# A change to a kernel

A Trainium2 kernel in raw Bass. Each change is traced through the code before it is run; then its result is given, and at the end why.

## The inputs

From the reference program:

~~~python
kernel_name = 'mk_recurrent_d1_jaxref_r4_1a1044'
_drawn_inputs = setup_inputs
def setup_inputs(seed: int=0):
    np.random.seed(seed)
    _w = jnp.asarray
    def _L0_attn_setup():
        import jax, jax.numpy as jnp
        import numpy as np
        BASE_THETA = 0.5
        K_DOP = 0.2
        K_NOR = 0.15
        K_SERO = 0.1
        DIM = 256
        key = jax.random.key(seed)
        ks = jax.random.split(key, 9)
        scale = 1.0 / np.sqrt(DIM)
        x = jax.random.normal(ks[0], (2, 512, DIM), dtype=jnp.float32)
        Wq = jax.random.normal(ks[1], (DIM, DIM), dtype=jnp.float32) * scale
        bq = jnp.zeros((DIM,), dtype=jnp.float32)
        Wk = jax.random.normal(ks[2], (DIM, DIM), dtype=jnp.float32) * scale
        bk = jnp.zeros((DIM,), dtype=jnp.float32)
        Wv = jax.random.normal(ks[3], (DIM, DIM), dtype=jnp.float32) * scale
        bv = jnp.zeros((DIM,), dtype=jnp.float32)
        Wo = jax.random.normal(ks[4], (DIM, DIM), dtype=jnp.float32) * scale
        bo = jnp.zeros((DIM,), dtype=jnp.float32)
        return {'x': x, 'Wq': Wq, 'bq': bq, 'Wk': Wk, 'bk': bk, 'Wv': Wv, 'bv': bv, 'Wo': Wo, 'bo': bo}
    _L0_attn_in = _L0_attn_setup()
    def _L0_ffn_setup():
        import jax, jax.numpy as jnp
        import numpy as np
        B, S, D, E, H = (4, 512, 256, 8, 1024)
        key = jax.random.key(seed)
        ks = jax.random.split(key, 7)
        scale_d = 1.0 / np.sqrt(D)
        scale_h = 1.0 / np.sqrt(H)
        return {'x': jax.random.normal(ks[0], (B, S, D), dtype=jnp.float32), 'Wr': jax.random.uniform(ks[1], (D, E), jnp.float32, -scale_d, scale_d), 'br': jnp.zeros((E,), jnp.float32), 'W1': jax.random.uniform(ks[2], (E, D, H), jnp.float32, -scale_d, scale_d), 'b1': jax.random.uniform(ks[3], (E, H), jnp.float32, -scale_d, scale_d), 'W2': jax.random.uniform(ks[4], (E, H, D), jnp.float32, -scale_h, scale_h), 'b2': jax.random.uniform(ks[5], (E, D), jnp.float32, -scale_h, scale_h)}
    _L0_ffn_in = _L0_ffn_setup()
    _d = {'L0_attn_x': _L0_attn_in['x'], 'L0_attn_Wq': _L0_attn_in['Wq'], 'L0_attn_bq': _L0_attn_in['bq'], 'L0_attn_Wk': _L0_attn_in['Wk'], 'L0_attn_bk': _L0_attn_in['bk'], 'L0_attn_Wv': _L0_attn_in['Wv'], 'L0_attn_bv': _L0_attn_in['bv'], 'L0_attn_Wo': _L0_attn_in['Wo'], 'L0_attn_bo': _L0_attn_in['bo'], 'L0_ffn_Wr': _L0_ffn_in['Wr'], 'L0_ffn_br': _L0_ffn_in['br'], 'L0_ffn_W1': _L0_ffn_in['W1'], 'L0_ffn_b1': _L0_ffn_in['b1'], 'L0_ffn_W2': _L0_ffn_in['W2'], 'L0_ffn_b2': _L0_ffn_in['b2']}
    _x0 = _d['L0_attn_x']
    _d['L0_attn_x'] = jax.random.normal(jax.random.fold_in(jax.random.key(seed), 1), (4, 1024, 256), dtype=_x0.dtype)
    del _x0
    return _d
def setup_inputs(seed=0):
    import zlib
    import numpy as np
    out = dict(_drawn_inputs(seed))
    spreads = {'L0_attn_bq': (0.0, 0.8),
     'L0_attn_bk': (0.0, 0.8),
     'L0_attn_bv': (0.0, 0.8),
     'L0_attn_bo': (0.0, 0.8),
     'L0_ffn_br': (0.0, 0.612)}
    factors = {'L0_attn_Wq': 4.104,
     'L0_attn_Wk': 3.927,
     'L0_attn_Wv': 3.808,
     'L0_attn_Wo': 3.193,
     'L0_ffn_Wr': 3.069,
     'L0_ffn_W1': 3.018,
     'L0_ffn_b1': 8.0,
     'L0_ffn_W2': 2.841,
     'L0_ffn_b2': 8.0}
    for name, (base, spread) in spreads.items():
        noise = np.random.default_rng([zlib.crc32(name.encode()), seed]).standard_normal(out[name].shape)
        drawn = base * np.exp(spread * noise) if base else spread * noise
        out[name] = jnp.asarray(drawn.astype(out[name].dtype))
    for name, factor in factors.items():
        out[name] = (out[name] * factor).astype(out[name].dtype)
    return out
~~~

## The kernel

This version passes the check below. Parts that the changes do not touch are left out, as marked.

~~~python
from contextlib import ExitStack
import concourse.bass as bass
from concourse import mybir
P = 128
F32 = mybir.dt.float32
F32R = mybir.dt.float32r
I32 = mybir.dt.int32
ALU = mybir.AluOpType
ACT = mybir.ActivationFunctionType
X = mybir.AxisListType.X
LN_EPS = 1e-5
BASE_THETA, K_SIGMOID, K_TANH, K_RELU = 0.5, 0.2, 0.15, 0.1
def block_attention_moe(nc, x, Wq, bq, Wk, bk, Wv, bv, Wo, bo, Wr, br, W1, b1, W2, b2, out):
    B, S, D = x.shape
    E, _, H = W1.shape
    DC = D // P
    HC = H // P
    TPB = S // P
    NT = B * TPB
    UNIT = 2 * P
    MAX_UNITS = NT // 2 + E - 1
    HALF = S // 2
# ... lines 23 to 26 left out
    PAD = 48
# ... lines 28 to 36 left out
    with ExitStack() as ctx:
        def sb(name, shape, dt=F32):
            return ctx.enter_context(nc.sbuf_tensor(name, shape, dt))
        def sem(name):
            return ctx.enter_context(nc.semaphore(name))
        def view(stack, name, shape, dt=F32):
            return stack.enter_context(nc.sbuf_tensor(name, shape, dt))
        ps = ctx.enter_context(nc.psum_tensor("ps", [P, 8, 512], F32))
        ident = sb("ident", [P, P])
        before = sb("before", [P, P])
        before_r, ones_r = sb("before_r", [P, P], F32R), sb("ones_r", [P, P], F32R)
        ones = sb("ones", [P, P])
        zeros = sb("zeros", [P, 1])
        warm = sb("warm", [P, 4])
# ... lines 51 to 57 stand in the diff
        attn_const = sb("attn_const", [P, D])
        M_hi, M_lo = sb("M_hi", [P, DC, D], F32R), sb("M_lo", [P, DC, D], F32R)
        G_hi, G_lo = sb("G_hi", [P, DC, D], F32R), sb("G_lo", [P, DC, D], F32R)
        R_parts = sb("R_parts", [P, DC, PAD], F32R)
        small_w = sb("small_w", [P, DC, PAD])
# ... lines 63 to 70 left out
        xnT_hi, xnT_lo = [sb("xnT_hi", [P, DC, S], F32R)], [sb("xnT_lo", [P, DC, S], F32R)]
# ... lines 72 to 87 left out
        with ExitStack() as second:
            for kept, name in ((xnT_hi, "xnT_hi_2"), (xnT_lo, "xnT_lo_2"), (u_hi, "u_hi_2"), (u_lo, "u_lo_2")):
                kept.append(view(second, name, [P, DC, S], F32R))
# ... lines 91 to 95 left out
        with ExitStack() as ends:
            g_tile, x_tile = view(ends, "g_tile", [P, RING, D]), view(ends, "x_tile", [P, RING, D])
        w1_raw_odd, w2_raw_odd = sb("w1_raw_odd", [P, DC, H]), sb("w2_raw_odd", [P, HC, D])
# ... lines 99 to 107 stand in the diff
            hidT_h, hidT_l = view(experts, "hidT_h", [P, HC, UNIT], F32R), view(experts, "hidT_l", [P, HC, UNIT], F32R)
        theta = sb("theta", [P, 2, S])
        tanh_s, relu_s = sb("tanh_s", [P, S]), sb("relu_s", [P, S])
        pT_hi = [sb(f"pT_hi{i}", [P, TPB, P], F32R) for i in range(2)]
        pT_lo = [sb(f"pT_lo{i}", [P, TPB, P], F32R) for i in range(2)]
        with ExitStack() as late:
            half_s = view(late, "half_s", [P, 2, D])
        with ExitStack() as moe_rows:
            y_sb, g_sb = view(moe_rows, "y_sb", [P, 2, D]), view(moe_rows, "g_sb", [P, 2, D])
            row = view(moe_rows, "row", [P, 2, D])
# ... lines 118 to 129 left out
        column_i, column, lane = sb("column_i", [P, NT], I32), sb("column", [P, NT]), sb("lane", [P, NT])
        x0_in = [sem("x0_in0"), sem("x0_in1")]
        x_in = [None] + [sem(f"x_in{b}") for b in range(1, B)]
        small_in, wqk_in, wo_in, wv_in, router_in = (sem("small_in"), sem("wqk_in"), sem("wo_in"), sem("wv_in"),
                                                     sem("router_in"))
# ... lines 135 to 145 stand in the diff
        var_ready, std_ready, scales_ready = sem("var_ready"), sem("std_ready"), sem("scales_ready")
        xn_act, xn_dve, xn_pool = sem("xn_act"), sem("xn_dve"), sem("xn_pool")
        lnT_done, lnT_hi, lnT_lo = sem("lnT_done"), sem("lnT_hi"), sem("lnT_lo")
# ... lines 149 to 166 left out
        u_done, u_high, u_ready = sem("u_done"), sem("u_high"), sem("u_ready")
# ... lines 168 to 178 left out
        chunked = lambda w: w.rearrange("(c p) n -> p c n", p=P)
        pair_of = lambda bank: bank.rearrange("p (i d) -> p i d", d=D)
        blocks_of = lambda bank: bank.rearrange("p (c n) -> p c n", n=P)
# ... lines 182 to 188 stand in the diff
        V_BANKS = [[0, 1, 2, 3], [4, 5, 4, 5], [7, 7, 7, 7], [7, 7, 7, 7]]
        def u_job(b, q):
            if b == 0:
                return q % 2, q // 2, U_BANKS[b][q]
            return q // 2, q % 2, U_BANKS[b][q]
# ... lines 194 to 231 left out
        def _(sp):
            def load_x(first, count, done):
                sp.dma_start(xn_all[:, first:first + count, :],
# ... lines 235 to 243 stand in the diff
                sp.dma_start(raw_of(e)[0][:, :, :], W1[e].rearrange("(c p) n -> p c n", p=P)
                             ).then_inc(w1_in[place_of(e)], 16)
            def load_w2(e):
# ... lines 247 to 251 left out
            def store_xn(b):
                sp.dma_start(xn_rows[b * S:(b + 1) * S, :].rearrange("(i p) d -> p i d", p=P),
                             xn_all[:, b * TPB:(b + 1) * TPB, :]).then_inc(xn_out, 16)
# ... lines 255 to 262 stand in the diff
                sp.wait_ge(xn_pool, i + 3)
                store_xn(b)
                if i < 2:
# ... lines 266 to 271 left out
            def load_b2(e):
                sp.dma_start(b2_all[e % 2][:, :], b2[e:e + 1, :].to_broadcast([P, D])).then_inc(b2_in, 16)
            def load_turned(b):
                sp.wait_ge(lnT_lo, 4 + DC * (b - 1))
# ... lines 276 to 328 left out
        def _(pool):
# ... lines 330 to 347 left out
            def normalize(tiles):
                for i in tiles:
                    last = nc.gpsimd.tensor_scalar(xn_all[:, i, :], xn_all[:, i, :], rstd[:, i:i + 1],
                                                   shift[:, i:i + 1], ALU.mult, ALU.add)
                last.then_inc(xn_pool, 1)
# ... lines 353 to 358 left out
            def low_w2(e):
                for i, piece in enumerate(halves(w2_hi[0])):
                    pool.wait_ge(w2_high, e * 2 + i + 1)
                    nc.gpsimd.tensor_tensor(w2_lo[e % 2][:, piece, :], raw_of(e)[1][:, piece, :],
                                            w2_hi[e % 2][:, piece, :].bitcast(F32), ALU.subtract
                                            ).then_inc(w2_split, 1)
            pool.wait_ge(scales_ready, 1)
            normalize(range(3, 4))
            pool.wait_ge(scales_ready, 2)
# ... lines 368 to 373 stand in the diff
            low_w1(0)
            low_w2(0)
            pool.wait_ge(masks_ready, 6)
# ... lines 377 to 379 left out
            for q in range(4):
                for i in range(q * TPB, (q + 1) * TPB):
                    last = nc.gpsimd.tensor_scalar(token_at[:, i, :], column_id[:, :], column[:, i:i + 1],
                                                   token_id[:, i:i + 1], ALU.is_equal, ALU.mult)
# ... lines 384 to 405 left out
            for p, n in enumerate(COMBINED):
# ... lines 407 to 418 left out
                nc.gpsimd.tensor_tensor(g_tile[:, spot, :], half, g_tile[:, spot, :], ALU.mult).then_inc(scaled, 1)
                pool.wait_ge(scaled, p + 1)
                pool.wait_ge(xt_in[spot], turn * 16)
                nc.gpsimd.tensor_tensor(g_tile[:, spot, :], g_tile[:, spot, :], x_tile[:, spot, :], ALU.add
# ... lines 423 to 428 stand in the diff
            act.dma_start(wo_raw[:, :, :], chunked(Wo)).then_inc(wo_in, 16)
# ... lines 430 to 436 stand in the diff
                act.wait_ge(var_ready, group + 1)
                nc.scalar.activation(std[:, tiles], std[:, tiles], ACT.Sqrt).then_inc(std_ready, 1)
            def normalize(tiles):
                for i in tiles:
# ... lines 441 to 448 stand in the diff
                    act.wait_ge(kept_out, 16)
                    act.wait_ge(logits_done, 3)
                kept = passing_xT if i < 2 else own_xT
                nc.scalar.activation(kept[:, q % 2, (q // 2) * HALF:(q // 2 + 1) * HALF], ps[:, TURN_BANKS[q], :],
                                     ACT.Copy).then_inc(turned_kept, 1)
            def high_u(b, q):
                act.wait_ge(u_done, b * 4 + q + 1)
                m, h, bank = u_job(b, q)
                nc.scalar.activation(u_hi[place_of_batch(b)][:, m, h * HALF:(h + 1) * HALF], ps[:, bank, :], ACT.Identity,
                                     bias=r_col[:, m:m + 1]).then_inc(u_high, 1)
# ... lines 459 to 462 left out
            def high_xT(b, chunks=range(DC)):
# ... lines 464 to 471 left out
                for k in chunks:
                    nc.scalar.activation(xnT_hi[place_of_batch(b)][:, k, :], own_xT[:, k, :], ACT.Copy
                                         ).then_inc(lnT_hi, 1)
            def high_w1(landed, par, raw, pieces):
                act.wait_ge(landed[0], landed[1] * 16)
                for cols in HIDDEN_HALVES[pieces]:
                    nc.scalar.activation(w1_hi[par][:, :, cols], raw[:, :, cols], ACT.Copy).then_inc(w1_high, 1)
            def high_w2(landed, par, raw, pieces):
                act.wait_ge(landed[0], landed[1] * 16)
                for piece in halves(raw)[pieces]:
                    nc.scalar.activation(w2_hi[par][:, piece, :], raw[:, piece, :], ACT.Copy).then_inc(w2_high, 1)
            both = slice(0, 2)
            def acts(n, h):
                j = n % TPB
                bank, cols = ps[:, S_BANK + 2 * (j % 2) + h, :], slice(h * HALF, (h + 1) * HALF)
                act.wait_ge(scores_done, n * 2 + h + 1)
                nc.scalar.activation(theta[:, j % 2, cols], bank, ACT.Tanh, bias=c_half[:, n:n + 1], scale=0.5)
                nc.scalar.activation(tanh_s[:, cols], bank, ACT.Tanh, bias=c_all[:, n:n + 1]).then_inc(tanhs_done, 1)
                nc.scalar.activation(relu_s[:, cols], bank, ACT.Relu, bias=c_all[:, n:n + 1], scale=KR
                                     ).then_inc(acts_done, 1)
            def exps(n):
                j = n % TPB
                act.wait_ge(theta_done, n + 1)
                for h in range(2):
                    part = theta[:, j % 2, h * HALF:(h + 1) * HALF]
                    nc.scalar.activation(part, part, ACT.Exp, bias=neg_max[:, j % 2, 1:2], scale=-1.0
                                         ).then_inc(exp_done, 1)
            def transposed_high(n):
                if n in ROUTING:
                    act.wait_ge(pT_done, n * 2 + 1)
                    nc.scalar.activation(pT_hi[n % 2][:, 0:TPB // 2, :], blocks_of(pT_bank(n, 0)), ACT.Copy
                                         ).then_inc(pT_hi0, 1)
                act.wait_ge(pT_done, n * 2 + 2)
                nc.scalar.activation(pT_hi[n % 2][:, TPB // 2:, :], blocks_of(pT_bank(n, 1)), ACT.Copy
# ... lines 506 to 512 stand in the diff
                                     ACT.Copy).then_inc(lnT_hi, 1)
            square_root(0, slice(0, 4))
            act.wait_ge(scales_ready, 1)
# ... lines 516 to 537 stand in the diff
            for q in range(2, 4):
                keep_turned(0, q)
            for h in range(2):
                acts(1, h)
            nc.scalar.activation(warm[:, 2:3], zeros[:, 0:1], ACT.Sqrt)
            square_root(3, slice(TPB, 3 * TPB))
# ... lines 544 to 575 left out
            def row_high(u):
                act.wait_ge(rowT_done, u + 1)
                nc.scalar.activation(rowT_h[:, :, :], ps[:, ROW_BANK, :].rearrange("p (c n) -> p c n", c=DC),
                                     ACT.Copy).then_inc(rowT_hi, 1)
# ... lines 580 to 589 left out
            def gelus_half(u, par):
                act.wait_ge(hid_done, u * 4 + 1)
                act.wait_ge(hidT_ready, u * 4 + 1)
                nc.scalar.activation(hid[:, 0, :], ps[:, HID_BANK, :], ACT.Copy).then_inc(act_kept, 1)
# ... lines 594 to 603 left out
                for s in range(2, 4):
                    nc.scalar.activation(hidT_h[:, 2 * s:2 * s + 2, 0:P], half_gelus(s), ACT.Copy).then_inc(gelu_done, 1)
            def gate(u):
                act.wait_ge(y_biased, u + 1)
                act.wait_ge(g_stored, u * 16 + 16)
                nc.scalar.activation(g_sb[:, :, :], y_sb[:, :, :], ACT.Tanh, scale=0.5).then_inc(y_tanh, 1)
# ... lines 610 to 613 left out
            def pick_b1(e):
                nc.scalar.activation(b1_now[:, e % 2, :], b1_cols[:, e * HC:(e + 1) * HC], ACT.Copy).then_inc(b1_picked, 1)
# ... lines 616 to 706 left out
        def _(pe):
            mm = nc.tensor.matmul
            def product(dst, a_hi, a_lo, b_hi, b_lo, first, last):
                mm(dst, a_hi, b_hi, start=first, stop=False)
                mm(dst, a_hi, b_lo, start=False, stop=False)
                return mm(dst, a_lo, b_hi, start=False, stop=last)
# ... lines 713 to 733 stand in the diff
                                               xn_all[:, i0 + i, k * P:(k + 1) * P], ident[:, :])
# ... lines 735 to 753 stand in the diff
                for k in range(DC):
                    if b == 0 and q % 2 == 0:
                        pe.wait_ge(lnT_lo, q + k + 1)
                    rows, cols = slice(m * P, (m + 1) * P), slice(h * HALF, (h + 1) * HALF)
                    last = product(ps[:, bank, :], M_hi[:, k, rows], M_lo[:, k, rows],
                                   xnT_hi[at][:, k, cols], xnT_lo[at][:, k, cols], k == 0, k == DC - 1)
                    if k == DC - 1:
# ... lines 761 to 770 stand in the diff
                    cols = slice((2 * q + i) * P, (2 * q + i + 1) * P)
                    for k in range(DC):
                        last = product(bank[:, i * D:(i + 1) * D], xnT_hi[at][:, k, cols], xnT_lo[at][:, k, cols],
# ... lines 774 to 778 left out
            def scores(n, turned_batch=None):
                j, at = n % TPB, place_of_batch(n // TPB)
                for h in range(2):
                    for k in range(DC):
                        rows, cols = slice(j * P, (j + 1) * P), slice(h * HALF, (h + 1) * HALF)
# ... lines 784 to 843 left out
            def route(i, t):
                kept = passing_xT if i < 2 else own_xT
# ... lines 846 to 852 left out
            def route_0(t):
                if t == 0:
                    pe.wait_ge(R_ready, 1)
                if t == 4:
                    pe.wait_ge(c_ready, 1)
                for k in range(DC):
                    cols = slice(t * P, (t + 1) * P)
                    bank = ps[:, 6, t * PAD:(t + 1) * PAD]
                    mm(bank, xnT_hi[0][:, k, cols], R_parts[:, k, :],
                       start=k == 0, stop=False)
                    last = mm(bank, xnT_lo[0][:, k, cols], R_parts[:, k, :],
# ... lines 864 to 878 stand in the diff
                                               wo_raw[:, fc, ec * P:(ec + 1) * P], ident[:, :])
            last.then_inc(woT_done, 1)
            u_product(0, 2, [0, 1])
            u_product(0, 3, [2, 3])
            pe.wait_ge(u_ready, 2)
# ... lines 884 to 890 stand in the diff
                    last = mm(ps[:, 7, m * D:(m + 1) * D], wv_raw[:, ec, m * P:(m + 1) * P], woT[:, ec, :],
                              start=ec == 0, stop=ec == DC - 1)
                    if m == DC - 1 and ec == DC - 1:
# ... lines 894 to 901 stand in the diff
            transposes(0)
            pe.wait_ge(G_ready, 1)
            for q in range(4):
# ... lines 905 to 937 left out
            pe.wait_ge(lnT_lo, 4 + DC)
# ... lines 939 to 952 left out
            def turn_rows(u):
                pe.wait_ge(row_in, u * 32 + 32)
                for k in range(DC):
                    for a in range(2):
                        first = (2 * k + a) * P
# ... lines 958 to 960 left out
            def hidden(u, par, split):
                pe.wait_ge(rowT_ready, u + 1)
                for c in range(HC):
# ... lines 964 to 966 left out
                    bank = ps[:, HID_BANK + c // 2, c % 2 * UNIT:(c % 2 + 1) * UNIT]
# ... lines 968 to 972 left out
            def tile_out(a, par, c):
                rows = slice(a * P, (a + 1) * P)
# ... lines 975 to 1032 left out
            def job(n):
                kind, b, q = next_job(n)
                if kind == "u":
                    if q:
                        pe.wait_ge(u_ready, b * 4 + q)
                    else:
                        pe.wait_ge(lnT_lo, 4 + DC * b)
# ... lines 1040 to 1095 left out
        def _(dve):
            v = nc.vector
            steps = [0]
            def step(ins):
                steps[0] += 1
                ins.then_inc(dve_step, 1)
                dve.wait_ge(dve_step, steps[0])
# ... lines 1103 to 1106 left out
            def row_statistics(tiles):
                for i in tiles:
                    last = v.bn_stats(stats[:, i, :], xn_all[:, i, :])
                return last
            def variances(first, stop):
                now = slice(first, stop)
                for i in range(first, stop):
                    last = v.bn_aggr(mean_var[:, i, :], stats[:, i, :])
                step(last)
                v.tensor_scalar(std[:, now], mean_var[:, now, 1], LN_EPS, None, ALU.add).then_inc(var_ready, 1)
            def scales(group, first, stop):
                now = slice(first, stop)
                dve.wait_ge(std_ready, group + 1)
                step(v.reciprocal(rstd[:, now], std[:, now]))
                v.scalar_tensor_tensor(shift[:, now], mean_var[:, now, 0], -1.0, rstd[:, now], ALU.mult, ALU.mult
                                       ).then_inc(scales_ready, 1)
            def low_xT_0(q):
                cols = slice((q // 2) * HALF, (q // 2 + 1) * HALF)
                dve.wait_ge(lnT_hi, q + 1)
                v.tensor_tensor(xnT_lo[0][:, q % 2, cols], ps[:, q, :], xnT_hi[0][:, q % 2, cols].bitcast(F32),
                                ALU.subtract).then_inc(lnT_lo, 1)
            def low_xT(b, chunks=range(DC)):
                at = place_of_batch(b)
                for k in chunks:
                    dve.wait_ge(lnT_hi, 4 + DC * (b - 1) + k + 1)
                    v.tensor_tensor(xnT_lo[at][:, k, :], own_xT[:, k, :], xnT_hi[at][:, k, :].bitcast(F32),
                                    ALU.subtract).then_inc(lnT_lo, 1)
            def low_u(b, q):
                dve.wait_ge(u_high, b * 4 + q + 1)
                m, h, bank = u_job(b, q)
                cols = slice(h * HALF, (h + 1) * HALF)
                v.scalar_tensor_tensor(u_lo[place_of_batch(b)][:, m, cols], ps[:, bank, :], r_col[:, m:m + 1],
                                       u_hi[place_of_batch(b)][:, m, cols].bitcast(F32), ALU.add, ALU.subtract).then_inc(u_ready, 1)
            def low_v(b, q):
                dve.wait_ge(v_high, b * 4 + q + 1)
                v.tensor_tensor(v_lo[place_of_batch(b)][:, 2 * q:2 * q + 2, 0:D], pair_of(ps[:, V_BANKS[b][q], :]),
                                v_hi[place_of_batch(b)][:, 2 * q:2 * q + 2, 0:D].bitcast(F32), ALU.subtract).then_inc(v_ready, 1)
            def score_offsets(cols, source):
                step(v.tensor_scalar(c_all[:, cols], source, kappa[:, 0:1], None, ALU.add))
                v.tensor_scalar(c_half[:, cols], c_all[:, cols], 0.5, None, ALU.mult).then_inc(c_ready, 1)
            def thetas(n, halves=range(2)):
                j = n % TPB
                for h in halves:
                    cols = slice(h * HALF, (h + 1) * HALF)
                    part = theta[:, j % 2, cols]
                    dve.wait_ge(tanhs_done, n * 2 + h + 1)
                    v.scalar_tensor_tensor(part, tanh_s[:, cols], KT, part, ALU.mult, ALU.add).then_inc(mixed, 1)
                    dve.wait_ge(mixed, n * 3 + 2 * h + 1)
                    dve.wait_ge(acts_done, n * 2 + h + 1)
                    least = neg_max[:, j % 2, h:h + 1]
                    ins = v.tensor_tensor_reduce(out=part, in0=part, in1=relu_s[:, cols], scale=-KA,
                                                 scalar=3.0e38 if h == 0 else neg_max[:, j % 2, 0:1],
                                                 op0=ALU.add, op1=ALU.min, accum_out=least)
                    ins.then_inc(mixed if h == 0 else theta_done, 1)
                    if h == 0 and len(halves) == 2:
                        dve.wait_ge(mixed, n * 3 + 2)
            def transposed_parts(n):
                dve.wait_ge(pT_done, n * 2 + 1)
                bank = [blocks_of(pT_bank(n, h)) for h in range(2)]
                hi, lo = pT_hi[n % 2], pT_lo[n % 2]
                if n not in ROUTING:
                    v.tensor_copy(hi[:, 0:4, :], bank[0]).then_inc(pT_hi0, 1)
                dve.wait_ge(pT_hi0, n + 1)
                v.tensor_tensor(lo[:, 0:4, :], bank[0], hi[:, 0:4, :].bitcast(F32), ALU.subtract).then_inc(pT_ready, 1)
                dve.wait_ge(pT_hi1, n + 1)
                v.tensor_tensor(lo[:, 4:8, :], bank[1], hi[:, 4:8, :].bitcast(F32), ALU.subtract).then_inc(pT_ready, 1)
            def finish(n):
                dve.wait_ge(pv_done, n + 1)
                bank = o_bank(n)
                v.reciprocal(rden[:, n % 2:n % 2 + 1], bank[:, D:D + 1]).then_inc(rden_ready, 1)
# ... lines 1177 to 1184 left out
                v.scalar_tensor_tensor(half, bank[:, 0:D], rden[:, n % 2:n % 2 + 1], attn_const[:, :],
                                       ALU.mult, ALU.add).then_inc(half_s_ready, 1)
# ... lines 1187 to 1194 left out
            v.memset(R_parts[:, :, 2 * SM:PAD].bitcast(F32), 0.0)
            step(v.memset(small_w[:, :, E + 1:PAD], 0.0))
            step(v.memset(keep_scan[:, :, 0:1], 0.0))
            def normalize(tiles):
                for i in tiles:
                    last = v.tensor_scalar(xn_all[:, i, :], xn_all[:, i, :], rstd[:, i:i + 1], shift[:, i:i + 1],
                                           ALU.mult, ALU.add)
# ... lines 1202 to 1214 stand in the diff
            scales(0, 0, 4)
# ... lines 1216 to 1241 stand in the diff
            for q in range(2, 4):
# ... lines 1243 to 1251 stand in the diff
            logits_0 = padded(ps[:, 6, 0:TPB * PAD])
            def score_offsets_0(tiles):
                step(v.tensor_scalar(c_all[:, tiles], logits_0[:, tiles, E], kappa[:, 0:1], None, ALU.add))
                step(v.tensor_tensor(c_all[:, tiles], logits_0[:, tiles, SM + E], c_all[:, tiles], ALU.add))
                v.tensor_scalar(c_half[:, tiles], c_all[:, tiles], 0.5, None, ALU.mult).then_inc(c_ready, 1)
            dve.wait_ge(logits_done, 1)
            score_offsets_0(slice(0, 4))
# ... lines 1259 to 1266 stand in the diff
                step(v.tensor_tensor(by_token(logits[:, :, tiles]), source[:, :, 0:E], over_rows(count), ALU.add))
            def assign(b):
                now, after = slice(b * TPB, (b + 1) * TPB), slice(b * TPB + 1, (b + 1) * TPB + 1)
                step(v.tensor_reduce(best[:, now], by_token(logits[:, :, now]), X, ALU.max))
                step(v.tensor_tensor(tagged[:, :, now], logits[:, :, now], over_experts(best[:, now], TPB), ALU.is_ge))
                step(v.scalar_tensor_tensor(tagged[:, :, now], tagged[:, :, now], float(-E), expert_key[:, :, now],
                                            ALU.mult, ALU.add))
                step(v.tensor_reduce(tag_all[:, now], by_token(tagged[:, :, now]), X, ALU.min))
                step(v.tensor_tensor(onehot[:, :, after], tagged[:, :, now], over_experts(tag_all[:, now], TPB),
                                     ALU.is_equal))
            def take_turned(i):
                b = TURNED[i]
                dve.wait_ge(logits_done, 3 + i)
                now = slice(b * TPB, (b + 1) * TPB)
# ... lines 1281 to 1290 stand in the diff
                                 logits_0[:, :, SM:SM + E], ALU.add))
            score_offsets_0(slice(4, TPB))
# ... lines 1293 to 1299 stand in the diff
            thetas(1)
            scales(3, TPB, 3 * TPB)
            transposed_parts(0)
# ... lines 1303 to 1348 left out
            v.tensor_scalar(column[:, :], column_i[:, :], 1.0, None, ALU.mult).then_inc(slot_g_ready, 1)
# ... lines 1350 to 1385 left out
            def row_low(u):
                dve.wait_ge(rowT_hi, u + 1)
                v.tensor_tensor(rowT_l[:, :, :], ps[:, ROW_BANK, :].rearrange("p (c n) -> p c n", c=DC),
                                rowT_h[:, :, :].bitcast(F32), ALU.subtract).then_inc(rowT_ready, 1)
# ... lines 1390 to 1423 left out
            def first_unit_of(u, full, e, par):
# ... lines 1425 to 1431 left out
                for i, cols in enumerate(HIDDEN_HALVES):
                    dve.wait_ge(w1_high, e * 2 + i + 3)
                    v.tensor_tensor(w1_lo[other][:, :, cols], raw[:, :, cols],
                                    w1_hi[other][:, :, cols].bitcast(F32), ALU.subtract).then_inc(w1_split, 1)
# ... lines 1436 to 1440 left out
            def low_w2(e, other, i):
# ... lines 1442 to 1444 left out
                v.tensor_tensor(w2_lo[other][:, piece, :], raw[:, piece, :],
                                w2_hi[other][:, piece, :].bitcast(F32), ALU.subtract).then_inc(w2_split, 1)
# ... lines 1447 to 1529 left out
            v.tensor_tensor(offset, g_last, attn_const[:, :], ALU.mult).then_inc(last_offset, 1)
            dve.wait_ge(last_offset, 1)
            dve.wait_ge(xt_in[n % RING], (n // RING + 1) * 16)
            v.tensor_tensor(x_last, x_last, offset, ALU.add).then_inc(last_added, 1)
# ... lines 1534 to 1540 left out
            v.tensor_tensor(g_last, g_last, x_last, ALU.add).then_inc(last_ready, 1)
# ... lines 1542 to 1559 left out
~~~

## The check

Each version is built for the chip and then run in the instruction-level simulator with its race detector on. The run must end, and the outputs must be finite and agree with the reference within bounds. A version can fail by a data race, a semaphore race, a deadlock, NaN or inf, wrong values, a read of memory that it has not written, or a refusal by the build. The simulator fills memory that was never written with NaN and refuses most reads of bytes that still belong to an earlier tile.

## Change 1, to the kernel above

~~~diff
--- before.py
+++ after.py
@@ -51,7 +51,7 @@
         bias_rows = sb("bias_rows", [3 * DC, P])
         bias_cols = sb("bias_cols", [P, 3 * DC])
         BQ, BK, BV = 0, DC, 2 * DC
-        bo_row = sb("bo_row", [1, D])
+        bo_all = sb("bo_all", [P, D])
         br_all = sb("br_all", [P, E])
         kappa = sb("kappa", [P, 1])
         r_col = sb("r_col", [P, DC])
@@ -99,9 +99,10 @@
         with ExitStack() as constants:
             view(constants, "batch_0_scores", [P, 4 * S])
             wq_raw, wv_raw = view(constants, "wq_raw", [P, DC, D]), view(constants, "wv_raw", [P, DC, D])
-            wk_raw = view(constants, "wk_raw", [P, DC, D])
+            wk_raw = view(constants, "wk_raw", [P, DC, D + 1])
             wo_raw, woT = view(constants, "wo_raw", [P, DC, D]), view(constants, "woT", [P, DC, D])
-            bq_wide, bv_wide = view(constants, "bq_wide", [P, DC, P]), view(constants, "bv_wide", [P, DC, P])
+            bv_wide = view(constants, "bv_wide", [P, DC, P])
+            bq_all, bk_all = view(constants, "bq_all", [P, D]), view(constants, "bk_all", [P, D])
         with ExitStack() as experts:
             w1_raw_even = view(experts, "w1_raw_even", [P, DC, H])
             w2_raw_even = view(experts, "w2_raw_even", [P, HC, D])
@@ -135,11 +136,11 @@
         masks_ready, pool_step, dve_step = sem("masks_ready"), sem("pool_step"), sem("dve_step")
         zeros_ready, b1_rows_in, tail_filled = sem("zeros_ready"), sem("b1_rows_in"), sem("tail_filled")
         passed = sem("passed")
-        biasT_done, bias_kept, M_done, r_done, offsets_done, woT_done = (
-            sem("biasT_done"), sem("bias_kept"), sem("M_done"), sem("r_done"), sem("offsets_done"), sem("woT_done"))
+        biasT_done, bias_kept, M_done, r_done, woT_done = (
+            sem("biasT_done"), sem("bias_kept"), sem("M_done"), sem("r_done"), sem("woT_done"))
+        pairs_in, bo_in, bo_halved = sem("pairs_in"), sem("bo_in"), sem("bo_halved")
         bv_ready = sem("bv_ready")
-        woT_kept, wide_ready, G_done, const_done = (sem("woT_kept"), sem("wide_ready"), sem("G_done"),
-                                                    sem("const_done"))
+        woT_kept, G_done, const_done = sem("woT_kept"), sem("G_done"), sem("const_done")
         M_high, M_ready, r_ready, R_ready, G_high, G_ready, const_kept = (
             sem("M_high"), sem("M_ready"), sem("r_ready"), sem("R_ready"), sem("G_high"), sem("G_ready"),
             sem("const_kept"))
@@ -182,7 +183,7 @@
         padded = lambda columns: columns.rearrange("p (c n) -> p c n", n=PAD)
         S_BANK, PT_BANK, O_BANK = 0, 4, 6
         TURN_BANKS = [7, 6, 7, 6]
-        BIAS_COL, R_COL, KAPPA_COL, KEY_COL = D, D + 3 * DC, 0, PAD
+        BIAS_COL, R_COL, M_BANK = D, D + 3 * DC, 2
         B1_COL = 2 * P
         HID_BANK, Y_BANK, ROW_BANK = 2, 6, 7
         U_BANKS = [[4, 5, 2, 3], [1, 2, 3, 0], [7, 7, 7, 7], [7, 7, 7, 7]]
@@ -235,9 +236,9 @@
                              x_rows[first * P:(first + count) * P, :].rearrange("(i p) d -> p i d", p=P)
                              ).then_inc(done, 16)
             load_x(0, 4, x0_in[0])
-            sp.dma_start(wk_raw[:, :, :], chunked(Wk)).then_inc(wqk_in, 16)
-            for first, src in ((BQ, bq), (BK, bk), (BV, bv)):
-                sp.dma_start(bias_rows[first:first + DC, :], src.rearrange("(c p) -> c p", p=P)).then_inc(small_in, 16)
+            sp.dma_start(wk_raw[:, :, 0:D], chunked(Wk)).then_inc(wqk_in, 16)
+            for kept, src in ((bq_all, bq), (bk_all, bk)):
+                sp.dma_start(kept[:, :], src.rearrange("(a d) -> a d", a=1).to_broadcast([P, D])).then_inc(pairs_in, 16)
             for b in TURNED:
                 load_x(b * TPB, TPB, x_in[b])
             def load_w1(e):
@@ -255,8 +256,8 @@
             def store_turned(i):
                 sp.wait_ge(turned_kept, 4 * (i + 1))
                 sp.dma_start(kept_xT[TURNED[i]], flat_xT(passing_xT)).then_inc(kept_out, 16)
-            sp.wait_ge(xn_act, 1)
-            sp.wait_ge(xn_dve, 2)
+            sp.wait_ge(xn_act, 2)
+            sp.wait_ge(xn_dve, 1)
             sp.wait_ge(xn_pool, 2)
             store_xn(0)
             for i, b in enumerate(TURNED):
@@ -368,6 +369,8 @@
             normalize(range(6, TPB))
             pool.wait_ge(scales_ready, 3)
             normalize(range(3 * TPB, 4 * TPB))
+            pool.wait_ge(bo_in, 16)
+            nc.gpsimd.tensor_scalar(bo_all[:, :], bo_all[:, :], 0.5, 0.0, ALU.mult, ALU.add).then_inc(bo_halved, 1)
             pool.wait_ge(scales_ready, 4)
             normalize(range(2 * TPB, 3 * TPB))
             normalize(range(TPB, 2 * TPB))
@@ -423,6 +426,8 @@
                                         ).then_inc(out_ready, 1)
         @block.scalar
         def _(act):
+            for first, src in ((BQ, bq), (BK, bk), (BV, bv)):
+                act.dma_start(bias_rows[first:first + DC, :], src.rearrange("(c p) -> c p", p=P)).then_inc(small_in, 16)
             act.dma_start(wq_raw[:, :, :], chunked(Wq)).then_inc(wqk_in, 16)
             act.dma_start(xn_all[:, 4:TPB, :], x_rows[4 * P:S, :].rearrange("(i p) d -> p i d", p=P)
                           ).then_inc(x0_in[1], 16)
@@ -430,7 +435,7 @@
             act.dma_start(wv_raw[:, :, :], chunked(Wv)).then_inc(wv_in, 16)
             act.dma_start(small_w[:, :, 0:E], chunked(Wr)).then_inc(router_in, 16)
             act.dma_start(br_all[:, :], br.rearrange("(a e) -> a e", a=1).to_broadcast([P, E])).then_inc(router_in, 16)
-            act.dma_start(bo_row[:, :], bo.rearrange("(a d) -> a d", a=1)).then_inc(router_in, 16)
+            act.dma_start(bo_all[:, :], bo.rearrange("(a d) -> a d", a=1).to_broadcast([P, D])).then_inc(bo_in, 16)
             act.wait_ge(zeros_ready, 1)
             nc.scalar.activation(warm[:, 0:1], zeros[:, 0:1], ACT.Sqrt)
             def square_root(group, tiles):
@@ -441,8 +446,6 @@
                     last = nc.scalar.activation(xn_all[:, i, :], xn_all[:, i, :], ACT.Identity,
                                                 scale=rstd[:, i:i + 1], bias=shift[:, i:i + 1])
                 last.then_inc(xn_act, 1)
-            def batch_tiles(b):
-                return slice(b * TPB, (b + 1) * TPB)
             def keep_turned(i, q):
                 act.wait_ge(turned, i * 4 + q + 1)
                 if i == 1 and q == 0:
@@ -506,7 +509,7 @@
                                      ).then_inc(pT_hi1, 1)
             def high_M(m):
                 act.wait_ge(M_done, m + 1)
-                nc.scalar.activation(M_hi[:, m, :], ps[:, 4 + m, 0:D], ACT.Copy).then_inc(M_high, 1)
+                nc.scalar.activation(M_hi[:, m, :], ps[:, M_BANK + m, 0:D], ACT.Copy).then_inc(M_high, 1)
             def high_xT_0(q):
                 act.wait_ge(lnT_done, q + 1)
                 nc.scalar.activation(xnT_hi[0][:, q % 2, (q // 2) * HALF:(q // 2 + 1) * HALF], ps[:, q, :],
@@ -516,22 +519,31 @@
             normalize(range(2))
             for m in range(DC):
                 high_M(m)
+            high_xT_0(0)
+            square_root(1, slice(4, TPB))
+            high_xT_0(1)
+            act.wait_ge(scales_ready, 2)
+            normalize(range(4, 6))
+            for q in range(2, 4):
+                high_xT_0(q)
+            act.wait_ge(r_ready, 1)
             for q in range(2):
-                high_xT_0(q)
-            square_root(1, slice(4, TPB))
-            act.wait_ge(r_ready, 1)
-            high_u(0, 0)
-            high_xT_0(2)
-            high_xT_0(3)
-            for q in range(1, 4):
                 high_u(0, q)
-            square_root(2, batch_tiles(3))
+            nc.scalar.activation(bv_wide[:, :, :], bias_cols[:, BV:BV + DC].rearrange("p (c n) -> p c n", n=1
+                                                                                      ).to_broadcast([P, DC, P]),
+                                 ACT.Copy).then_inc(bv_ready, 1)
+            act.wait_ge(woT_done, 1)
+            nc.scalar.activation(woT[:, :, :], ps[:, 7, :].rearrange("p (c f) -> p c f", c=DC), ACT.Copy
+                                 ).then_inc(woT_kept, 1)
+            for q in range(2, 4):
+                high_u(0, q)
+            square_root(2, slice(3 * TPB, 4 * TPB))
             nc.scalar.activation(warm[:, 1:2], zeros[:, 0:1], ACT.Exp)
             act.wait_ge(c_ready, 1)
-            acts(0, 0)
+            for h in range(2):
+                acts(0, h)
             act.wait_ge(G_done, 1)
             nc.scalar.activation(G_hi[:, :, :], pair_of(ps[:, 7, :]), ACT.Copy).then_inc(G_high, 1)
-            acts(0, 1)
             for q in range(2):
                 keep_turned(0, q)
             exps(0)
@@ -713,21 +725,22 @@
             pe.wait_ge(masks_ready, 1)
             for _ in range(8):
                 mm(ps[:, 3, 0:P], ident[:, :], ident[:, :], start=True, stop=True)
-            pe.wait_ge(wqk_in, 16 * 2)
-            for m in range(DC):
-                for ec in range(DC):
-                    last = mm(ps[:, 4 + m, 0:D], wq_raw[:, ec, m * P:(m + 1) * P], wk_raw[:, ec, :],
-                              start=ec == 0, stop=ec == DC - 1)
-                last.then_inc(M_done, 1)
             pe.wait_ge(small_in, 16 * 3)
             nr = 3 * DC
             nc.tensor.transpose(ps[:, 6, BIAS_COL:BIAS_COL + nr], bias_rows[:, :], ident[0:nr, 0:nr]
                                 ).then_inc(biasT_done, 1)
+            pe.wait_ge(bias_kept, 2)
+            pe.wait_ge(wqk_in, 16 * 2)
+            for m in range(DC):
+                for ec in range(DC):
+                    last = mm(ps[:, M_BANK + m, 0:D + 1], wq_raw[:, ec, m * P:(m + 1) * P], wk_raw[:, ec, :],
+                              start=ec == 0, stop=ec == DC - 1)
+                last.then_inc(M_done, 1)
             def turn_0(q):
                 k, i0 = q % 2, (q // 2) * 4
                 if q % 2 == 0:
-                    pe.wait_ge(xn_act, 1)
-                    pe.wait_ge(xn_dve, q // 2 + 1)
+                    pe.wait_ge(xn_act, q // 2 + 1)
+                    pe.wait_ge(xn_dve, 1)
                     pe.wait_ge(xn_pool, q // 2 + 1)
                 for i in range(4):
                     last = nc.tensor.transpose(ps[:, q, i * P:(i + 1) * P],
@@ -735,19 +748,34 @@
                 last.then_inc(lnT_done, 1)
             def repeated(column):
                 return bias_cols[:, column:column + 1].to_broadcast([P, PAD])
-            def bias_product(bank, column, weights, bias):
+            def r_product():
                 for m in range(DC):
                     for ec in range(DC):
-                        last = mm(ps[:, bank, column + m * PAD:column + (m + 1) * PAD],
-                                  weights[:, ec, m * P:(m + 1) * P], repeated(bias + ec),
+                        last = mm(ps[:, 6, R_COL + m * PAD:R_COL + (m + 1) * PAD],
+                                  wk_raw[:, ec, m * P:(m + 1) * P], repeated(BQ + ec),
                                   start=ec == 0, stop=ec == DC - 1)
-                return last
-            def offset_products():
-                pe.wait_ge(wide_ready, 1)
-                for ec in range(DC):
-                    mm(ps[:, 7, KAPPA_COL:KAPPA_COL + PAD], bq_wide[:, ec, :], repeated(BK + ec),
-                       start=ec == 0, stop=ec == DC - 1)
-                bias_product(7, KEY_COL, wq_raw, BK).then_inc(offsets_done, 1)
+                last.then_inc(r_done, 1)
+            def first_u():
+                def one(q, k, weights, rows, **ends):
+                    m, h, bank = u_job(0, q)
+                    return mm(ps[:, bank, :], weights[:, k, m * P:(m + 1) * P], rows[:, k, h * HALF:(h + 1) * HALF],
+                              **ends)
+                pe.wait_ge(M_high, DC)
+                for k in range(DC):
+                    pe.wait_ge(lnT_hi, k + 1)
+                    for q in range(2):
+                        one(q, k, M_hi, xnT_hi[0], start=k == 0, stop=False)
+                pe.wait_ge(M_ready, DC)
+                for k in range(DC):
+                    for q in range(2):
+                        one(q, k, M_lo, xnT_hi[0], start=False, stop=False)
+                turn_0(2)
+                turn_0(3)
+                for q in range(2):
+                    for k in range(DC):
+                        pe.wait_ge(lnT_lo, k + 1)
+                        last = one(q, k, M_hi, xnT_lo[0], start=False, stop=k == DC - 1)
+                    last.then_inc(u_done, 1)
             def u_product(b, q, routed=()):
                 m, h, bank = u_job(b, q)
                 at = place_of_batch(b)
@@ -761,10 +789,6 @@
                         last.then_inc(u_done, 1)
                     for t in routed[k:k + 1]:
                         route_0(t)
-                    if b == 0 and q == 0 and k == 0:
-                        offset_products()
-                    if b == 0 and q == 1:
-                        turn_0(2 + k)
             def v_product(b, q, routed_batch=None):
                 bank, at = ps[:, V_BANKS[b][q], :], place_of_batch(b)
                 for i in range(2):
@@ -864,15 +888,11 @@
                               start=False, stop=k == DC - 1)
                 if t % 4 == 3:
                     last.then_inc(logits_done, 1)
+            r_product()
             turn_0(0)
             turn_0(1)
-            pe.wait_ge(bias_kept, 1)
-            bias_product(6, R_COL, wk_raw, BQ).then_inc(r_done, 1)
-            pe.wait_ge(M_ready, DC)
-            u_product(0, 0)
-            u_product(0, 1)
+            first_u()
             pe.wait_ge(wo_in, 16)
-            pe.wait_ge(R_ready, 1)
             for ec in range(DC):
                 for fc in range(DC):
                     last = nc.tensor.transpose(ps[:, 7, ec * D + fc * P:ec * D + (fc + 1) * P],
@@ -884,7 +904,6 @@
             scores(0)
             pe.wait_ge(woT_kept, 1)
             pe.wait_ge(bv_ready, 1)
-            pe.wait_ge(router_in, 16 * 3)
             pe.wait_ge(wv_in, 16)
             for m in range(DC):
                 for ec in range(DC):
@@ -894,8 +913,8 @@
                         last.then_inc(G_done, 1)
                     route_0(4 + 2 * m + ec)
             for ec in range(DC):
-                mm(ps[:, PT_BANK, 0:D], bv_wide[:, ec, :], woT[:, ec, :], start=ec == 0, stop=False)
-            mm(ps[:, PT_BANK, 0:D], ones[0:1, :], bo_row[:, :], start=False, stop=True).then_inc(const_done, 1)
+                last = mm(ps[:, PT_BANK, 0:D], bv_wide[:, ec, :], woT[:, ec, :], start=ec == 0, stop=ec == DC - 1)
+            last.then_inc(const_done, 1)
             pe.wait_ge(u_ready, 4)
             scores(1, turned_batch=0)
             pe.wait_ge(const_kept, 1)
@@ -1202,13 +1221,11 @@
                 last.then_inc(xn_dve, 1)
             def low_M(m):
                 dve.wait_ge(M_high, m + 1)
-                v.tensor_tensor(M_lo[:, m, :], ps[:, 4 + m, 0:D], M_hi[:, m, :].bitcast(F32), ALU.subtract
+                v.tensor_tensor(M_lo[:, m, :], ps[:, M_BANK + m, 0:D], M_hi[:, m, :].bitcast(F32), ALU.subtract
                                 ).then_inc(M_ready, 1)
-            def widened(wide, bias, done):
-                for ec in range(DC):
-                    last = v.tensor_scalar(wide[:, ec, :], ones[:, :], bias_cols[:, bias + ec:bias + ec + 1], None,
-                                           ALU.mult)
-                last.then_inc(done, 1)
+            dve.wait_ge(biasT_done, 1)
+            v.tensor_copy(wk_raw[:, :, D], ps[:, 6, BIAS_COL + BK:BIAS_COL + BK + DC]).then_inc(bias_kept, 1)
+            v.tensor_copy(bias_cols[:, :], ps[:, 6, BIAS_COL:BIAS_COL + 3 * DC]).then_inc(bias_kept, 1)
             dve.wait_ge(x0_in[0], 16)
             step(row_statistics(range(4)))
             variances(0, 4)
@@ -1216,26 +1233,18 @@
             dve.wait_ge(scales_ready, 1)
             normalize(range(2, 3))
             dve.wait_ge(x0_in[1], 16)
-            statistics = row_statistics(range(4, TPB))
-            dve.wait_ge(biasT_done, 1)
-            v.tensor_copy(bias_cols[:, :], ps[:, 6, BIAS_COL:BIAS_COL + 3 * DC]).then_inc(bias_kept, 1)
+            step(row_statistics(range(4, TPB)))
+            variances(4, TPB)
+            dve.wait_ge(M_high, DC)
+            step(v.tensor_copy(small_w[:, :, E], ps[:, M_BANK:M_BANK + DC, D]))
             for m in range(DC):
                 low_M(m)
-            dve.wait_ge(bias_kept, 1)
-            widened(bq_wide, BQ, wide_ready)
+            scales(1, 4, TPB)
             for q in range(2):
                 low_xT_0(q)
-            step(statistics)
-            variances(4, TPB)
-            scales(1, 4, TPB)
-            dve.wait_ge(scales_ready, 2)
-            normalize(range(4, 6))
             dve.wait_ge(r_done, 1)
             v.tensor_copy(r_col[:, :], padded(ps[:, 6, R_COL:R_COL + DC * PAD])[:, :, 0]).then_inc(r_ready, 1)
-            dve.wait_ge(router_in, 16 * 3)
-            dve.wait_ge(offsets_done, 1)
-            v.tensor_copy(kappa[:, :], ps[:, 7, KAPPA_COL:KAPPA_COL + 1])
-            step(v.tensor_copy(small_w[:, :, E], padded(ps[:, 7, KEY_COL:KEY_COL + DC * PAD])[:, :, 0]))
+            dve.wait_ge(router_in, 16 * 2)
             step(v.tensor_copy(R_parts[:, :, 0:SM], small_w[:, :, 0:SM]))
             v.tensor_tensor(R_parts[:, :, SM:2 * SM], small_w[:, :, 0:SM], R_parts[:, :, 0:SM].bitcast(F32),
                             ALU.subtract).then_inc(R_ready, 1)
@@ -1243,9 +1252,9 @@
                 low_xT_0(q)
             for q in range(2):
                 low_u(0, q)
-            widened(bv_wide, BV, bv_ready)
-            dve.wait_ge(woT_done, 1)
-            v.tensor_copy(woT[:, :, :], ps[:, 7, :].rearrange("p (c f) -> p c f", c=DC)).then_inc(woT_kept, 1)
+            dve.wait_ge(pairs_in, 16 * 2)
+            v.tensor_tensor_reduce(out=bq_all[:, :], in0=bq_all[:, :], in1=bk_all[:, :], scale=1.0, scalar=0.0,
+                                   op0=ALU.mult, op1=ALU.add, accum_out=kappa[:, :])
             dve.wait_ge(x_in[3], 16)
             step(row_statistics(range(3 * TPB, 4 * TPB)))
             variances(3 * TPB, 4 * TPB)
@@ -1259,8 +1268,6 @@
             scales(2, 3 * TPB, 4 * TPB)
             for q in range(2, 4):
                 low_u(0, q)
-            dve.wait_ge(x_in[2], 16)
-            row_statistics(range(2 * TPB, 3 * TPB))
             over_rows = lambda n: br_all[:, :].rearrange("p (a e) -> p a e", a=1).to_broadcast([P, n, E])
             def take_logits(tiles, source):
                 count = tiles.stop - tiles.start
@@ -1281,10 +1288,12 @@
                 source = padded(ps[:, 7, 0:TPB * PAD])
                 take_logits(now, source)
                 score_offsets(now, source[:, :, E])
+            thetas(0, [0])
+            dve.wait_ge(x_in[2], 16)
+            row_statistics(range(2 * TPB, 2 * TPB + 2))
             dve.wait_ge(G_high, 1)
             v.tensor_tensor(G_lo[:, :, :], pair_of(ps[:, 7, :]), G_hi[:, :, :].bitcast(F32), ALU.subtract
                             ).then_inc(G_ready, 1)
-            thetas(0, [0])
             dve.wait_ge(logits_done, 2)
             take_logits(slice(0, TPB), logits_0)
             step(v.tensor_tensor(by_token(logits[:, :, 0:TPB]), by_token(logits[:, :, 0:TPB]),
@@ -1293,7 +1302,10 @@
             dve.wait_ge(mixed, 2)
             thetas(0, [1])
             dve.wait_ge(const_done, 1)
-            v.tensor_scalar(attn_const[:, :], ps[:, PT_BANK, 0:D], 0.5, None, ALU.mult).then_inc(const_kept, 1)
+            dve.wait_ge(bo_halved, 1)
+            v.scalar_tensor_tensor(attn_const[:, :], ps[:, PT_BANK, 0:D], 0.5, bo_all[:, :], ALU.mult, ALU.add
+                                   ).then_inc(const_kept, 1)
+            row_statistics(range(2 * TPB + 2, 3 * TPB))
             dve.wait_ge(x_in[1], 16)
             step(row_statistics(range(TPB, 2 * TPB)))
             variances(TPB, 3 * TPB)
~~~

### Trace

1. The hunks, in order.
   - `bo_row [1, D]` becomes `bo_all [P, D]`.
   - `wk_raw` widens to D+1 columns, `bq_wide` goes, and `bq_all` and `bk_all` come.
   - Semaphores `offsets_done` and `wide_ready` go; `pairs_in`, `bo_in` and `bo_halved` come. `M_BANK = 2` is new.
   - SP loads Wk into columns 0:D and broadcasts bq and bk. Its `xn_act` and `xn_dve` waits swap to 2 and 1.
   - Pool halves `bo_all`.
   - ACT takes the bias_rows DMAs, normalizes tiles 4-5, builds `bv_wide`, copies woT, and reorders its `high_u` and `acts` calls.
   - PE transposes the biases first, then makes M with 257 columns in banks 2-3, then `r_product`, `first_u` and the const product without bo.
   - DVE writes `wk_raw[:, :, D]`, takes the key column from M, computes kappa by a reduce, and moves statistics, `thetas(0, [0])` and the const step.

2. SBUF overlay. In `constants`, batch_0_scores takes 16384 bytes, wq and wv 4096, wk 2056, wo and woT 4096, bv_wide 1024, and bq_all and bk_all 2048. The sizes add up to 29704, against 28672 before. The `experts` stack is 8192 × 4 = 32768 and theta through pT_lo is also 32768, so peak space does not move. The new tail lies under `pT_lo[1]`, which was clear before. Does a pT write meet a live constant? pT_lo is written only by DVE in `transposed_parts`, behind `pT_done`. The bq_all and bk_all accesses are two DMAs closed by `dve.wait_ge(pairs_in, 16 * 2)` and the DVE reduce itself, earlier on the same FIFO engine with `step` waits between. pT_hi covers wq, wv, wk and part of wo, whose readers are PE instructions ahead of `transposes(0)`. Closed.

3. Extra column of wk_raw. M reads `wk_raw[:, ec, :]`, 257 columns. Columns 0:D come from the SP DMA and column D from `v.tensor_copy(wk_raw[:, :, D], ps[:, 6, BIAS_COL + BK:...])`. PE passes `bias_kept` ≥ 2 and `wqk_in` ≥ 32, the full sum of two DMAs. DMA and DVE bytes are disjoint. The output is 257 × 4 = 1028 bytes, inside one 2 KiB bank. The values are Wq-chunk transposed times bk, which is what `bias_product(7, KEY_COL, wq_raw, BK)` gave.

4. Cycle at the start? The PE transpose needs only `small_in` 48 and masks. DVE waits `biasT_done`, copies twice and raises `bias_kept` to 2; nothing on DVE before this needs M. `small_in` now comes from ACT's first DMAs, which wait on nothing. No cycle.

5. Banks 2 and 3. The warm-up matmuls in bank 3 and M are both PE, in order. ACT `high_M(m)` reads after `M_done`. DVE waits `M_high` ≥ 2, reads `ps[:, 2:4, D]`, then `low_M` raises `M_ready` to 2. PE's `turn_0(2)` into bank 2 follows `pe.wait_ge(M_ready, DC)`. ACT and DVE do not overlap there, since DVE starts after both high copies. Later `u_product(0, 2)` writes bank 2 after `lnT_lo` ≥ 3, when quarter 2 has been read. At k = 1 it waits 4, which frees bank 3 for q = 3.

6. Bank 6. The bias transpose uses columns 256:262 and r uses 262:358. `r_product` follows `bias_kept` ≥ 2, so both DVE reads are over. r_col is read after `r_done`. The next PE write there is `route_0(0)`, behind `R_ready`, which DVE raises after the r_col copy. Dropping the separate `pe.wait_ge(R_ready, 1)` before the woT transposes matters only for bank 7, where kappa and key columns no longer live.

7. `first_u`. q = 0 and 1 use banks 4 and 5, both with h = 0. For k = 0 and 1 it issues M_hi·x_hi, then M_lo·x_hi, then M_hi·x_lo. All three terms appear for both k, with start only at k = 0 of the first pass. Waits are `M_high` 2, `lnT_hi` 1 and 2, `M_ready` 2, `lnT_lo` 1 and 2. The transposes between go to banks 2 and 3, and the Trainium skill states that a first_mm clear covers only its own bank, so the open groups keep their bits. `u_done` becomes 1, then 2.

8. Deadlock around `turn_0(2)`. It needs `xn_act` 2, `xn_dve` 1 and `xn_pool` 2. ACT runs high_M(0), high_M(1), high_xT_0(0), square_root(1), high_xT_0(1), waits `scales_ready` 2, then normalizes 4 and 5. DVE raises `var_ready` 2 before it waits for `M_high`, and `scales(1, 4, TPB)` needs only `std_ready` 2, which follows lnT_done 1. DVE reaches `scales_ready` 2 before its low_xT_0(0). Pool normalizes 6-7 at the same value. PE stands after the M_lo pass, whose needs were met. No cycle; tiles 0-1, 2, 3, 4-5 and 6-7 each have one writer. SP's 2/1/2 matches.

9. ACT afterwards. `r_ready` comes from DVE after `r_done`, which PE gave before `turn_0(0)`. `bias_cols` is read for `bv_wide` with no own wait, but r_ready is raised by DVE after the bias_cols copy and after PE saw bias_kept 2. `woT_done` needs only wo_in and first_u. woT is read from bank 7 by ACT; G writes bank 7 after `woT_kept`. The router wait of 32 matches two DMAs, Wr and br.

10. `small_w[:, :, E]` is now written possibly while the Wr DMA is in flight; that DMA covers 0:E only. R_parts reads both behind a `step` and `router_in` 32. The memset covered E+1:PAD.

11. Kappa. The reduce gives the sum of bq·bk·1.0 starting from 0.0, on every partition, so kappa is right. It has no increment of its own. Is it visible to `score_offsets_0`? The next DVE work is `step(row_statistics(...))`, a later instruction on a FIFO engine whose completion is awaited. The Trainium skill says the stale [P,1] read vanishes with a semaphore or an intervening DVE op. Both are present.

12. bo. Pool waits `bo_in` 16 and halves in place; operands are SBUF and the scalars are immediates. DVE waits `bo_halved`, then computes ps·0.5 + bo/2, one PSUM input and one SBUF input. That equals 0.5·(bv·woT + bo). Pool reaches it after `scales_ready` 3, which DVE gives before needing bo. The const group now starts at ec = 0 and stops at ec = 1, in bank 4, whose u data was read before `u_ready` 2.

13. The middle of DVE. `thetas(0, [0])` waits tanhs_done 1 and acts_done 1; ACT issues both halves after `c_ready` 1 with no wait on G. mixed goes 1, 2, and `thetas(0, [1])` waits 2, then 3. G_lo waits `G_high`, given after acts(0, 1). PE's G needs woT_kept, bv_ready and wv_in, and `route_0(4)` needs c_ready 1; all precede. The turning code inside `scores(1, turned_batch=0)` is left out; whatever it awaits on G or logits, DVE supplies without needing that turn.

14. Statistics of batch 2. Tiles 16-17 and 18-23 are taken after `x_in[2]`, before `step(row_statistics(range(TPB, 2 * TPB)))` and `variances(TPB, 3 * TPB)`. Pool overwrites those tiles only after `scales_ready` 4. Covered.

15. Weighing. No step leaves an unordered access, an unmet wait or a changed value. The riskiest new access is the reuse of banks 2 and 3 by `turn_0(2)` and `turn_0(3)` after M and its key column, closed by `pe.wait_ge(M_ready, DC)` with the DVE column copy placed before `low_M`. Residual risk lies in left-out lines that might still use an old count. The forecast is that the version passes.

Verdict before the run: it passes the check (chance of passing: 85 in 100).

### Result

The version passed the check.

## Why change 1 passed

A near version failed with a data race:

~~~text
PsumBankConflict: PSUM bank conflict (core 0): PE WRITE(ps) and the earlier DVE READ(ps) both use PSUM bank 2, partitions 0-31, and nothing orders them: the earlier instruction is DVE instruction #37 and engine PE is only synchronized with DVE instructions through #36.
Prior Instruction I-7686 : DVE TensorCopy out=[dt.float32@small_w_set+8:[[96, 128], [48, 2]]] in=[dt.float32@ps_set+1280:[[4096, 128], [512, 2]]]  update:S[dve_step]++1
[cut]
~~~

From that version to this one:

~~~diff
--- before.py
+++ after.py
@@ -1236,8 +1236,9 @@
             step(row_statistics(range(4, TPB)))
             variances(4, TPB)
+            dve.wait_ge(M_high, DC)
+            step(v.tensor_copy(small_w[:, :, E], ps[:, M_BANK:M_BANK + DC, D]))
             for m in range(DC):
                 low_M(m)
             scales(1, 4, TPB)
-            step(v.tensor_copy(small_w[:, :, E], ps[:, M_BANK:M_BANK + DC, D]))
             for q in range(2):
                 low_xT_0(q)
~~~

The easiest place to break was the reuse of PSUM banks 2 and 3. M and the key column (`ps[:, M_BANK + m, 0:D + 1]`) stand there, and `turn_0(2)` and `turn_0(3)` overwrite them. PE's licence is `pe.wait_ge(M_ready, DC)` in `first_u`. `M_ready` is raised only by `low_M`, so it covers the key column read only if that read precedes `low_M`. Here it does: `dve.wait_ge(M_high, DC)` and `step(v.tensor_copy(small_w[:, :, E], ps[:, M_BANK:M_BANK + DC, D]))` stand before the loop, and the wait also keeps DVE off both banks until ACT's copies have finished.

In the near version the copy stood after `scales(1, 4, TPB)`. The message names that copy: offset 1280 is 2·512 + 256, which is column D of bank 2. It is DVE instruction #37, while PE is synchronized only through #36. That fits the last instruction of `scales`, which PE learns of through `xn_act` and `xn_pool`. The PE write is likely `turn_0(2)`; the message does not name it.

The rule is in the message: two engines on one PSUM bank need an order. The Trainium skill's PSUM page says the same per bank and quadrant.

On a chip. No chip run of this version is shown, and a pass in the simulator leaves that open.

The trace in hindsight. The forecast was right. Step 5 decided it: it places the read of `ps[:, 2:4, D]` after `M_high` 2 and before `low_M`, and ties `turn_0(2)` to `M_ready` 2. Step 15 names the same access as the riskiest and gives the same closing lines; the near version fails exactly there.

Recounted: sizes of 29704 against 28672 bytes, 1028 bytes per M row, columns 256:262 and 262:358 in bank 6, `mixed` 1, 2, 3, and `router_in` 32.

Step 13 left open the turning code inside `scores(1, turned_batch=0)`, and step 15 left open old counts in lines left out. The pass settles both for the simulator only.

To carry over. When a new read of a PSUM bank is added beside readers whose semaphore frees that bank for PE, check that the read precedes, on its own engine, the increment that PE waits for, and that it follows the other engine's reads of the same bank.
